# A change to a kernel

A Trainium2 kernel in Tile for eight cores. Each change is traced through the code before it is run; then its result is given, and at the end why.

## The inputs

From the reference program:

~~~python
kernel_name = 'mk_adj_ffn_d1_adj_r2_43191f'
~~~

The reference program's inputs, by name, type and shape, before any split over the cores:

~~~text
x: bfloat16 [2048, 256]
adj: bfloat16 [2048, 2048]
L0_gnn_W_neigh: bfloat16 [256, 256]
L0_gnn_b_neigh: bfloat16 [256]
L0_gnn_W_self: bfloat16 [256, 256]
L0_gnn_b_self: bfloat16 [256]
L0_ffn_Wg: bfloat16 [256, 8]
L0_ffn_bg: bfloat16 [8]
L0_ffn_W1: bfloat16 [8, 256, 1024]
L0_ffn_b1: bfloat16 [8, 1024]
L0_ffn_W2: bfloat16 [8, 1024, 256]
L0_ffn_b2: bfloat16 [8, 256]
~~~

## The kernel

This version passes the check below.

~~~python
import concourse.bass as bass
from concourse import mybir
BF = mybir.dt.bfloat16
F32 = mybir.dt.float32
F32R = mybir.dt.float32r
ALU = mybir.AluOpType
ACT = mybir.ActivationFunctionType
ET = mybir.EngineType
ALL = [list(range(8))]
C0, C1 = 32, 64
H = 2
G4 = 4
EPS = 1e-5
HALF, TAIL = 64, 96
def input_shard_spec():
    rows = (("core_a", "core_b", "hbm"), None)
    return {"x": rows, "adj": rows}
def kernel(tc, ins, outs):
    nc = tc.nc
    V, S, G, T, Y = nc.vector, nc.scalar, nc.gpsimd, nc.tensor, nc.sync
    with tc.sbuf_pool(name="sbuf", bufs=1) as pool, tc.psum_pool(name="psum", bufs=7) as pp, \
            tc.psum_pool(name="psd", bufs=1) as pd:
        PIECES = (HALF, 128 - HALF, TAIL - 64, 64, 128 - TAIL)
        def ps(shape, dt=F32):
            return pp.tile(shape, dt, name="ps", tag="ps")
        def sb(name, shape, dt):
            return pool.tile(shape, dt, name=name)
        hallx = [[sb(f"hall{t}{h}", [128, 8, 128 + 16 * h], BF) for h in range(2)] for t in range(2)]
        hall = [[h[:, :, 0:128] for h in t] for t in hallx]
        xr = [sb("xr0", [128, 8, 2, C0], BF), sb("xr1", [128, 8, 2, C1], BF)]
        yr = [sb(f"yr{c}", [128, h, 256], BF) for c, h in enumerate((2, 2, 1, 1))]
        oall = [sb(f"oall{t}", [p, 8, 256], BF) for t, p in enumerate(PIECES)]
        with tc.collective(replica_groups=ALL, sems=15,
                           shared_outs=hall[0] + hall[1] + [a[:] for a in xr + yr + oall]) as cc, \
                tc.manual_schedule(engines={ET.PE, ET.Activation, ET.DVE, ET.Pool, ET.SP}):
            sems = iter(cc.sems)
            def exchange(dst, src, dep, **kw):
                sem = next(sems)
                inc = cc.remote_dma_broadcast_einops(dst, src, remote_sem=sem, **kw)
                return cc.wait_inc(sem, inc, acquire=[dep])
            xs = [sb(f"xs{t}", [128, 256], BF) for t in range(2)]
            wn = sb("wn", [128, 2, 256], BF)
            Y.dma_start(out=xs[0][:], in_=ins["x"][0:128, :])
            Y.dma_start(out=wn[:], in_=ins["L0_gnn_W_neigh"].rearrange("(t p) d -> p t d", p=128))
            Y.dma_start(out=xs[1][:], in_=ins["x"][128:256, :])
            wg = sb("wg", [128, 2, 8], BF)
            gb, b2, bg = [sb(n, [128, c], BF) for n, c in (("gb", 256), ("b2", 256), ("bg", 8))]
            for b in (gb, b2, bg):
                G.memset(b[:], 0.0)
            b1s = sb("b1s", [8, 128], BF)
            adj = [sb(f"adj{t}", [128, 2048], BF) for t in range(2)]
            def load_adj(t, q0, q1):
                c = slice(q0 * 512, q1 * 512)
                return adj[t][:, c], ins["adj"][t * 128:(t + 1) * 128, c]
            ws = sb("ws", [128, 2, 256], BF)
            for q in ((0, 0, 2), (0, 2, 4)):
                d, a = load_adj(*q)
                Y.dma_start(out=d, in_=a)
            Y.dma_start(out=gb[0:1, :], in_=ins["L0_gnn_b_neigh"][:].unsqueeze(0))
            Y.dma_start(out=gb[1:2, :], in_=ins["L0_gnn_b_self"][:].unsqueeze(0))
            d, a = load_adj(1, 0, 2)
            Y.dma_start(out=d, in_=a)
            Y.dma_start(out=ws[:], in_=ins["L0_gnn_W_self"].rearrange("(t p) d -> p t d", p=128))
            Y.dma_start(out=bg[0:1, :], in_=ins["L0_ffn_bg"][:].unsqueeze(0))
            mine = bass.ds(Y.partition_id(), 1)
            Y.dma_start(out=b2[0:1, :], in_=ins["L0_ffn_b2"][mine, :])
            Y.dma_start(out=b1s[:], in_=ins["L0_ffn_b1"][mine].rearrange("o (t p) -> (o t) p", p=128))
            S.preload_act_table_set("natural_log_exp_and_others")
            epst = sb("epst", [128, 1], F32)
            warm = sb("warm", [128, 512], BF)
            onesm = sb("onesm", [128, 128], BF)
            V.memset(warm[:], 0.0)
            V.memset(epst[:], EPS)
            V.memset(onesm[:], 1.0 / 256)
            ident = sb("ident", [128, 128], BF)
            identf = sb("identf", [128, 128], F32)
            ones = sb("ones", [128, 128], BF)
            tri = sb("tri", [128, 128], BF)
            iot = sb("iot", [128, G4, 16], BF)
            V.memset(ones[:], 1.0)
            mean = sb("mean", [128, 128], BF)
            G.affine_select(out=ident[:], in_=ones[:], compare_op=ALU.is_equal, fill=0.0, base=0,
                            pattern=[[-1, 128]], channel_multiplier=1)
            G.affine_select(out=tri[:], in_=ones[:], compare_op=ALU.is_gt, fill=0.0, base=0,
                            pattern=[[1, 128]], channel_multiplier=-1)
            G.affine_select(out=tri[:], in_=tri[:], compare_op=ALU.not_equal, fill=-256.0, base=0,
                            pattern=[[1, 128]], channel_multiplier=-1)
            G.iota(iot[:], [[16, G4], [1, 16]], base=-256, channel_multiplier=0,
                   allow_small_or_imprecise_dtypes=True)
            G.tensor_copy(identf[:], ident[:])
            G.memset(mean[:], 1.0 / 128)
            for t in range(2):
                V.memset(hallx[t][1][:, :, 128:129], 1.0)
            tie = sb("tie", [128, 8], F32)
            G.iota(tie[:], [[-1, 8]], base=0, channel_multiplier=0, allow_small_or_imprecise_dtypes=True)
            G.tensor_scalar(tie[:], tie[:], 1e-6, None, ALU.mult)
            def rsqrt(dst, var):
                S.activation(dst, var, ACT.Ln, bias=epst[:])
                S.activation(dst, dst, ACT.Exp, scale=-0.5)
            dps = pd.tile([128, 512], F32, name="dps")
            def busy(n, cols=256):
                for _ in range(n):
                    T.matmul(dps[:, 0:cols], warm[:, 0:128], warm[:, 0:cols], start=True, stop=True)
            busy(11)
            def transposed(dst, src, eng):
                p = ps([128, 2, 256], BF)
                for a in range(2):
                    for b in range(2):
                        T.transpose(p[:, b, a * 128:(a + 1) * 128], src[:, a, b * 128:(b + 1) * 128], ident[:])
                eng(dst[:], p[:])
            sta = sb("sta", [128, 2, 6], F32)
            mva = sb("mva", [128, 2, 2], F32)
            rsa = sb("rsa", [128, 2], F32)
            xc = [sb(f"xc{t}", [128, 256], BF) for t in range(2)]
            xcT = [sb(f"xcT{t}", [128, 2, 128], BF) for t in range(2)]
            g = [sb(f"g{t}", [128, 256], BF) for t in range(2)]
            wnT = sb("wnT", [128, 2, 256], BF)
            wsT = sb("wsT", [128, 2, 256], BF)
            w1 = sb("w1", [128, 2, 1024], BF)
            w2 = sb("w2", [128, 8, 256], BF)
            def after(first, *loads):
                for out, in_ in loads:
                    d = Y.dma_start(out=out, in_=in_)
                    tc.add_manual_dep(d.ins, first.ins.name,
                                      mybir.DependencyInfo(mybir.DependencyClass.Sync, mybir.DependencyReason.DATA),
                                      reason="queue order")
            def center(t):
                V.bn_stats(sta[:, t, :], xs[t][:])
                V.bn_aggr(mva[:, t, :], sta[:, t, :])
            def center_c(t):
                V.tensor_scalar(xc[t][:], xs[t][:], mva[:, t, 0:1], None, ALU.subtract)
            def center_s(t):
                rsqrt(rsa[:, t:t + 1], mva[:, t, 1:2])
            def center_t(t):
                p = ps([128, 2, 128], BF)
                for b in range(2):
                    T.transpose(p[:, b, :], xc[t][:, b * 128:(b + 1) * 128], ident[:])
                V.tensor_copy(xcT[t][:], p[:])
            def proj(t):
                for h in range(2):
                    c = slice(h * 128, (h + 1) * 128)
                    p = ps([128, 128])
                    for k in range(2):
                        T.matmul(p[:], xcT[t][:, k, :], wnT[:, k, c], start=k == 0, stop=k == 1)
                    if h:
                        V.tensor_scalar(g[t][:, c], p[:], rsa[:, t:t + 1], None, ALU.mult)
                    else:
                        S.activation(g[t][:, c], p[:], ACT.Copy, scale=rsa[:, t:t + 1])
                    last = exchange(hall[t][h], g[t][:, c], hall[t][h], repeat="R p f -> S p R f")
                return last
            adjT = [sb(f"adjT{t}", [128, 16, 128], BF) for t in range(2)]
            def adj_t(t, b0, b1):
                p = ps([128, b1 - b0, 128], BF)
                for b in range(b0, b1):
                    T.transpose(p[:, b - b0, :], adj[t][:, b * 128:(b + 1) * 128], ident[:])
                return p
            def adj_e(t, b0, p, ev):
                ev(adjT[t][:, b0:b0 + p.shape[1]], p[:])
            def adj_block(t, b0, b1, ev):
                adj_e(t, b0, adj_t(t, b0, b1), ev)
            degs = sb("degs", [128, 5], F32)
            V.memset(degs[:, 4:5], EPS)
            junk = sb("junk", [128, 512], BF)
            def degree(q, eng):
                a, d = adj[0][:, q * 512:(q + 1) * 512], degs[:, q:q + 1]
                if eng is S:
                    S.activation(junk[:], a, ACT.Copy, accum_out=d)
                else:
                    V.tensor_reduce(d, a, axis=mybir.AxisListType.X, op=ALU.add)
            center(0)
            for b in range(2):
                V.tensor_scalar(xc[0][:, b * 128:(b + 1) * 128], xs[0][:, b * 128:(b + 1) * 128], mva[:, 0, 0:1], None,
                                ALU.subtract)
            center_s(0)
            def wn_t(a):
                p = ps([128, 2, 128], BF)
                for b in range(2):
                    T.transpose(p[:, b, :], wn[:, a, b * 128:(b + 1) * 128], ident[:])
                S.copy(wnT[:, :, a * 128:(a + 1) * 128], p[:])
            wn_t(0)
            V.bn_stats(sta[:, 1, :], xs[1][:])
            for b in range(2):
                p = ps([128, 128], BF)
                T.transpose(p[:], xc[0][:, b * 128:(b + 1) * 128], ident[:])
                V.tensor_copy(xcT[0][:, b, :], p[:])
            V.bn_aggr(mva[:, 1, :], sta[:, 1, :])
            wn_t(1)
            center_c(1)
            degree(0, V)
            bias = sb("bias", [128, 256], F32)
            busy(1, 128)
            ag = proj(0)
            center_s(1)
            center_t(1)
            after(ag, (wg[:], ins["L0_ffn_Wg"].rearrange("(t p) e -> p t e", p=128)), load_adj(1, 2, 3), load_adj(1, 3, 4))
            adj0 = adj_t(0, 0, 8)
            degree(1, S)
            adj_e(0, 0, adj0, V.tensor_copy)
            ag = proj(1)
            after(ag, (w1[:], ins["L0_ffn_W1"][mine].rearrange("o (k p) f -> p (o k) f", p=128)),
                  (w2[:], ins["L0_ffn_W2"][mine].rearrange("o (k p) f -> p (o k) f", p=128)))
            adj_block(0, 8, 16, S.copy)
            transposed(wsT, ws, V.tensor_copy)
            degree(2, V)
            bip = ps([128, 256])
            T.matmul(bip[:], ones[:], gb[:], start=True, stop=True)
            S.copy(bias[:], bip[:])
            degree(3, S)
            hs = [sb(f"hs{t}", [128, 256], F32) for t in range(2)]
            rdeg = sb("rdeg", [128, 2], F32)
            hp = [None, None]
            def self_mm(t, add=True):
                hp[t] = ps([128, 256])
                for k in range(2):
                    T.matmul(hp[t][:], xcT[t][:, k, :], wsT[:, k, :], start=k == 0, stop=k == 1)
                if add:
                    self_add(t)
            def self_add(t):
                V.scalar_tensor_tensor(hs[t][:], hp[t][:], rsa[:, t:t + 1], bias[:], ALU.mult, ALU.add)
            def degree_inv(t, *steps):
                d = rdeg[:, t:t + 1]
                for step in steps:
                    if step:
                        V.reciprocal(d, d)
                    elif t:
                        V.tensor_scalar(d, op[1][1][:, 128:129], EPS, None, ALU.add)
                    else:
                        V.tensor_reduce(d, degs[:], axis=mybir.AxisListType.X, op=ALU.add)
            op = [[None, None], [None, None]]
            def nsum(i, half, r0=0, r1=8, cols=(0, 1)):
                for r in range(r0, r1):
                    b = 2 * r + half
                    for h in cols:
                        n = 128 + (i and h)
                        T.matmul(op[i][h][:, 0:n], adjT[i][:, b, :], hallx[half][h][:, r, 0:n],
                                 start=half == 0 and r == 0, stop=half == 1 and r == 7)
            op[0] = [ps([128, 128]) for _ in range(2)]
            nsum(0, 0, 0, 4, cols=(0,))
            adj_block(1, 0, 4, S.copy)
            self_mm(0)
            degree_inv(0, 0, 1)
            nsum(0, 0, 0, 4, cols=(1,))
            nsum(0, 0, 4, 8)
            nsum(0, 1, cols=(0,))
            nsum(0, 1, cols=(1,))
            adj_block(1, 4, 8, S.copy)
            gps = ps([128, 16])
            T.matmul(gps[:, 0:8], onesm[:], wg[:, 0, :], start=True, stop=False)
            T.matmul(gps[:, 0:8], onesm[:], wg[:, 1, :], start=False, stop=True)
            T.matmul(gps[:, 8:16], ones[:], bg[:], start=True, stop=True)
            wgc = sb("wgc", [128, 2, 8], F32)
            bgb = sb("bgb", [128, 8], F32)
            b2b = sb("b2b", [128, 256], F32)
            b1T = sb("b1T", [128, 8], F32)
            x1 = [sb(f"x1{t}", [128, 256], F32) for t in range(2)]
            t1 = [sb(f"t1{t}", [128, 256], F32) for t in range(2)]
            xn = [sb(f"xn{t}", [128, 256], BF) for t in range(2)]
            x1T = [sb(f"x1T{t}", [128, 2, 128], F32) for t in range(2)]
            stb = [sb(f"stb{t}", [128, 2, 6], F32) for t in range(2)]
            mvb = [sb(f"mvb{t}", [128, 2], F32) for t in range(2)]
            rsb = [sb(f"rsb{t}", [128, 1], F32) for t in range(2)]
            lg = [sb(f"lg{t}", [128, 8], F32) for t in range(2)]
            m8 = [sb(f"m8{t}", [128, 8], F32) for t in range(2)]
            mk = [sb(f"mk{t}", [128, 8], BF) for t in range(2)]
            nm = [sb(f"nm{t}", [128, 1], F32) for t in range(2)]
            base = sb("base", [128, 8], BF)
            ex = [sb(f"ex{t}", [128, 8], F32) for t in range(2)]
            sd = [sb(f"sd{t}", [128, G4, 8, 16], BF) for t in range(2)]
            sw = [sb(f"sw{t}", [128, G4, 8, 16], BF) for t in range(2)]
            wb = [sb(f"wb{t}", [128, 8], BF) for t in range(2)]
            em = [sb(f"em{t}", [128, 8], F32) for t in range(2)]
            sm = [sb(f"sm{t}", [128, 1], F32) for t in range(2)]
            swT = [sb(f"swT{t}", [128, G4, 128], BF) for t in range(2)]
            lp = [None, None]
            cp = [None, None]
            cols = [slice(0, 128), slice(128, 256)]
            def neigh(t, h):
                V.scalar_tensor_tensor(t1[t][:, cols[h]], op[t][h][:, 0:128], rdeg[:, t:t + 1], hs[t][:, cols[h]],
                                       ALU.mult, ALU.add)
            def relu_add(t, h):
                V.scalar_tensor_tensor(x1[t][:, cols[h]], t1[t][:, cols[h]], 0.0, xs[t][:, cols[h]], ALU.max, ALU.add)
            def stats(t, h):
                V.bn_stats(stb[t][:, h, :], x1[t][:, cols[h]])
            def stat_v(t):
                V.bn_aggr(mvb[t][:], stb[t][:].rearrange("p h s -> p (h s)"))
            def x1_t(t, ks=(0, 1)):
                for k in ks:
                    p = ps([128, 128])
                    T.transpose(p[:], x1[t][:, k * 128:(k + 1) * 128], identf[:])
                    S.copy(x1T[t][:, k, :], p[:])
            def stat_s(t):
                rsqrt(rsb[t][:], mvb[t][:, 1:2])
            def logits(t, *ks):
                for k in ks:
                    if k == t:
                        lp[t] = ps([128, 8])
                    T.matmul(lp[t][:], x1T[t][:, k, :].bitcast(F32R), wgc[:, k, :].bitcast(F32R), start=k == t, stop=k != t)
            def gate(t):
                V.scalar_tensor_tensor(lg[t][:], lp[t][:], rsb[t][:], bgb[:], ALU.mult, ALU.add)
                V.max(m8[t][:], lg[t][:])
                V.tensor_scalar(mk[t][:], lg[t][:], m8[t][:, 1:2], None, ALU.is_ge)
            def likelihood(t):
                V.tensor_scalar(nm[t][:], m8[t][:, 0:1], -1.0, None, ALU.mult)
                S.activation(ex[t][:], lg[t][:], ACT.Exp, bias=nm[t][:])
            def weight(t, step):
                if step == 0:
                    V.scalar_tensor_tensor(em[t][:], ex[t][:], 1.0, mk[t][:], ALU.mult, ALU.mult, accum_out=sm[t][:])
                elif step == 1:
                    V.reciprocal(sm[t][:], sm[t][:])
                else:
                    V.tensor_scalar(wb[t][:], em[t][:], sm[t][:], None, ALU.mult)
            def scale_slots(t, lo, hi):
                G.tensor_tensor(sw[t][:, lo:hi], sd[t][:, lo:hi],
                                wb[t][:].unsqueeze(1).unsqueeze(3).to_broadcast([128, hi - lo, 8, 16]), ALU.mult)
            def combine_mat(t, lo, hi, eng):
                p = ps([128, hi - lo, 128], BF)
                for i in range(lo, hi):
                    T.transpose(p[:, i - lo, :], sw[t][:, i].rearrange("p e c -> p (e c)"), ident[:])
                eng(swT[t][:, lo:hi], p[:])
            def rank(t):
                cp[t] = ps([128, 16])
                T.matmul(cp[t][:, 0:8], tri[:], mk[t][:], start=True, stop=t == 0)
                if t == 0:
                    T.matmul(cp[t][:, 8:16], ones[:], mk[t][:], start=True, stop=True)
                else:
                    T.matmul(cp[t][:, 0:8], mean[:], base[:], start=False, stop=True)
            def onehot(t, lo, hi, p0=0):
                n, m = hi - lo, 128 - p0
                V.tensor_tensor(sd[t][p0:, lo:hi],
                                iot[p0:, lo:hi, :].unsqueeze(2).to_broadcast([m, n, 8, 16]),
                                cp[t][p0:, 0:8].unsqueeze(1).unsqueeze(3).to_broadcast([m, n, 8, 16]), ALU.is_equal)
            G.memset(sd[1][0:TAIL, 3], 0.0)
            G.memset(sd[0][0:HALF, H:G4], 0.0)
            lim = sb("lim", [128, 2], F32)
            G.memset(lim[:], 64.0 - 256)
            G.memset(lim[0:HALF, 0:1], 32.0 - 256)
            G.memset(lim[0:TAIL, 1:2], 48.0 - 256)
            ov = [sb(f"ov{t}", [128, 9], BF) for t in range(2)]
            I32 = mybir.dt.int32
            nov = sb("nov", [128, 18], F32)
            nmax = sb("nmax", [128, 8], F32)
            imax = sb("imax", [128, 8], mybir.dt.uint32)
            novf = sb("novf", [1, 2], I32)
            f1 = sb("f1", [128, 2, 1024], BF)
            f2 = sb("f2", [128, 8, 256], BF)
            fb1 = sb("fb1", [8, 128], BF)
            fb2 = sb("fb2", [1, 256], BF)
            def overflow(t):
                V.scalar_tensor_tensor(ov[t][:, 0:8], cp[t][:, 0:8], lim[:, t:t + 1], mk[t][:],
                                       ALU.is_ge, ALU.mult, accum_out=ov[t][:, 8:9])
            def load_expert(e):
                e = bass.ds(e, 1)
                Y.dma_start(out=fb1[:], in_=ins["L0_ffn_b1"][e].rearrange("o (t p) -> (o t) p", p=128))
                Y.dma_start(out=fb2[:], in_=ins["L0_ffn_b2"][e, :])
                Y.dma_start(out=f1[:], in_=ins["L0_ffn_W1"][e].rearrange("o (k p) f -> p (o k) f", p=128))
                Y.dma_start(out=f2[:], in_=ins["L0_ffn_W2"][e].rearrange("o (k p) f -> p (o k) f", p=128))
            def overflow_sum():
                p = ps([128, 18])
                T.matmul(p[:, 0:9], ones[:], ov[1][:], start=True, stop=True)
                T.matmul(p[:, 9:18], ones[:], ov[0][:], start=True, stop=False)
                T.matmul(p[:, 17:18], ones[:], ov[1][:, 8:9], start=False, stop=True)
                V.tensor_copy(nov[:], p[:])
                V.tensor_copy(novf[:, 0:1], nov[0:1, 17:18])
                V.tensor_scalar(novf[:, 1:2], nov[0:1, 17:18], 0.0, None, ALU.is_gt)
                V.max(nmax[:], nov[:, 0:8])
                V.max_index(imax[:], nmax[:], nov[:, 0:8])
            def prefetch():
                some = Y.value_load(novf[0:1, 1:2], min_val=0, max_val=1)
                for arm in tc.Switch({ET.SP: some}, 2):
                    if arm:
                        load_expert(Y.value_load(imax[0:1, 0:1], min_val=0, max_val=7))
            xd = [sb("xd0", [128, 8, 2, C0], BF), sb("xd1", [128, 8, 2, C1], BF)]
            def send(i):
                exchange(xr[i][:].rearrange("p r k c -> p r (k c)"), xd[i][:].rearrange("p e k c -> p e (k c)"),
                         xr[i][:], rearrange="R p S f -> S p R f")
            dp1 = [None, None]
            def dispatch1_a():
                for k in range(2):
                    dp1[k] = ps([128, 8, C1])
                    T.matmul(dp1[k][:, :, 0:32], xn[0][:, k * 128:(k + 1) * 128],
                             sd[0][:, H:G4].rearrange("p h e c -> p e h c"), start=True, stop=False)
            def dispatch1_b():
                for h in range(2):
                    for k in ((0, 1), (1, 0))[h]:
                        T.matmul(dp1[k][:, :, h * 32:(h + 1) * 32], xn[1][:, k * 128:(k + 1) * 128],
                                 sd[1][:, h * H:(h + 1) * H].rearrange("p h e c -> p e h c"), start=h == 1, stop=True)
                for k in (1, 0):
                    (V.tensor_copy if k else S.copy)(xd[1][:, :, k, :], dp1[k][:])
                send(1)
            def gate_weights(k):
                V.tensor_tensor(wgc[:, k, :], wg[:, k, :], gps[:, 0:8], ALU.subtract)
            neigh(0, 0)
            relu_add(0, 0)
            neigh(0, 1)
            stats(0, 0)
            relu_add(0, 1)
            gate_weights(0)
            stats(0, 1)
            gate_weights(1)
            stat_v(0)
            V.tensor_tensor(bgb[:], gps[:, 8:16], tie[:], ALU.add)
            x1_t(0, (0,))
            self_mm(1)
            adj_block(1, 8, 10, S.copy)
            x1_t(0, (1,))
            stat_s(0)
            adj_block(1, 10, 14, S.copy)
            adj_block(1, 14, 16, S.copy)
            op[1] = [ps([128, 129]) for _ in range(2)]
            nsum(1, 0, 0, 2, cols=(1,))
            logits(0, 0, 1)
            G.tensor_scalar(xn[0][:], x1[0][:], mvb[0][:, 0:1], rsb[0][:], ALU.subtract, ALU.mult)
            gate(0)
            likelihood(0)
            nsum(1, 0, 2, 5, cols=(1,))
            nsum(1, 1, 0, 5, cols=(1,))
            nsum(1, 0, 5, 7, cols=(1,))
            nsum(1, 1, 5, 7, cols=(1,))
            rank(0)
            nsum(1, 0, 7, 8, cols=(1,))
            nsum(1, 1, 7, 8, cols=(1,))
            nsum(1, 0, 0, 8, cols=(0,))
            onehot(0, 0, H)
            degree_inv(1, 0)
            dp0 = [ps([128, 8, C0]) for _ in range(2)]
            for k in range(2):
                T.matmul(dp0[k][:], xn[0][:, k * 128:(k + 1) * 128],
                         sd[0][:, 0:H].rearrange("p h e c -> p e h c"), start=True, stop=True)
                S.copy(xd[0][:, :, k, :], dp0[k][:])
            nsum(1, 1, 0, 8, cols=(0,))
            weight(0, 0)
            degree_inv(1, 1)
            weight(0, 1)
            neigh(1, 1)
            weight(0, 2)
            relu_add(1, 1)
            neigh(1, 0)
            relu_add(1, 0)
            for h in (1, 0):
                stats(1, h)
            V.tensor_scalar(base[:], cp[0][:, 8:16], float(C0), 0.0, ALU.subtract, ALU.max)
            stat_v(1)
            onehot(0, H, G4, HALF)
            send(0)
            scale_slots(0, 0, H)
            x1_t(1, (1,))
            b2p = ps([128, 256])
            T.matmul(b2p[:], ones[:], b2[:], start=True, stop=True)
            b1p = ps([128, 8], BF)
            T.transpose(b1p[:], b1s[:], ident[0:8, 0:8])
            S.copy(b1T[:], b1p[:])
            S.copy(b2b[:], b2p[:])
            x1_t(1, (0,))
            stat_s(1)
            combine_mat(0, 0, H, S.copy)
            y = [sb(f"y{c}", [128, h, 256], BF) for c, h in enumerate((2, 2, 1, 1))]
            hts = [sb(f"ht{c}", [128, 8, H, 128], BF) for c in range(3)]
            src = [xr[0][:], xr[1][:, :, :, 0:32], xr[1][:, :, :, 32:64]]
            def up(c, f0=0, f1=8):
                for f in range(f0, f1):
                    p = ps([128, H, 128])
                    for k in range(2):
                        T.matmul(p[:], w1[:, k, f * 128:(f + 1) * 128],
                                 src[c][:, :, k, :].rearrange("p s (h c) -> p h s c", h=H), start=k == 0, stop=k == 1)
                    if f not in ((0, 5), (2, 4, 6))[c]:
                        S.activation(hts[c][:, f], p[:], ACT.Relu, bias=b1T[:, f:f + 1])
                    else:
                        V.tensor_scalar(hts[c][:, f], p[:], b1T[:, f:f + 1], 0.0, ALU.add, ALU.max)
            def down(c, y, j0=0, j1=H, mid=None, at=5):
                for j in range(j0, j1):
                    p = ps([128, 256])
                    for f in range(8):
                        if f == at and mid:
                            mid()
                        T.matmul(p[:], hts[c][:, f, j], w2[:, f, :], start=f == 0, stop=f == 7)
                    V.tensor_tensor(y[:, j if c < 2 else 0, :], p[:], b2b[:], ALU.add)
            def up1(g, f0=0, f1=8):
                for f in range(f0, f1):
                    p = ps([128, 128])
                    for k in range(2):
                        T.matmul(p[:], w1[:, k, f * 128:(f + 1) * 128],
                                 src[2][:, :, k, g * 16:(g + 1) * 16], start=k == 0, stop=k == 1)
                    if f % 2:
                        S.activation(hts[2][:, f, g], p[:], ACT.Relu, bias=b1T[:, f:f + 1])
                    else:
                        V.tensor_scalar(hts[2][:, f, g], p[:], b1T[:, f:f + 1], 0.0, ALU.add, ALU.max)
            def back(c):
                exchange(yr[c][:], y[c][:], yr[c][:], rearrange="R (S c) h f -> S (R c) h f")
            def late():
                engines = [ET.PE, ET.Activation, ET.DVE, ET.SP, ET.Pool]
                flag = nc.values_load(novf[0:1, 0:1], engines=engines, min_val=0, max_val=4096)
                with tc.If(flag > 0):
                    wo = [sb(f"wo{t}", [128, 8], F32) for t in range(2)]
                    xnT = sb("xnT", [128, 2, 256], BF)
                    fbT = sb("fbT", [128, 8], F32)
                    hf = sb("hf", [128, 8, 256], BF)
                    idx = sb("idx", [128, 8], F32)
                    first = sb("first", [128, 8], F32)
                    wf = sb("wf", [128, 1], F32)
                    nrest = sb("nrest", [128, 9], F32)
                    resti = sb("resti", [1, 9], I32)
                    dpb = dps[:].bitcast(BF)
                    def act(f, out, p):
                        if f % 2:
                            S.activation(out, p, ACT.Relu, bias=fbT[:, f:f + 1])
                        else:
                            V.tensor_scalar(out, p, fbT[:, f:f + 1], 0.0, ALU.add, ALU.max)
                    def bias_t():
                        T.transpose(dpb[:, 0:8], fb1[:], ident[0:8, 0:8])
                        V.tensor_copy(fbT[:], dpb[:, 0:8])
                    def project(t):
                        p = dps[:, 0:256]
                        T.matmul(p, ones[0:1, :], fb2[:], start=True, stop=False)
                        for f in range(8):
                            T.matmul(p, hf[:, f, t * 128:(t + 1) * 128], f2[:, f, :], start=False, stop=f == 7)
                        return p
                    G.iota(idx[:], [[1, 8]], base=0, channel_multiplier=0, allow_small_or_imprecise_dtypes=True)
                    for k in range(2):
                        T.transpose(dpb[:, k * 128:(k + 1) * 128], xn[1][:, k * 128:(k + 1) * 128], ident[:])
                    V.tensor_copy(xnT[:, :, 128:256], dpb[:, 0:256].rearrange("p (k c) -> p k c", k=2))
                    V.tensor_copy(wf[:], imax[:, 0:1])
                    V.tensor_scalar(first[:], idx[:], wf[:], None, ALU.is_equal)
                    for t in range(2):
                        V.tensor_tensor(wo[t][:], ov[t][:, 0:8], wb[t][:], ALU.mult)
                    V.tensor_tensor(nrest[:, 0:8], nov[:, 0:8], nov[:, 9:17], ALU.add)
                    V.tensor_tensor(idx[:], first[:], nov[:, 0:8], ALU.mult)
                    V.tensor_tensor(nrest[:, 0:8], nrest[:, 0:8], idx[:], ALU.subtract)
                    V.tensor_tensor(nrest[:, 8:9], nov[:, 17:18], nmax[:, 0:1], ALU.subtract)
                    V.tensor_copy(resti[:], nrest[0:1, :])
                    V.scalar_tensor_tensor(idx[:], first[:], 1.0, wo[1][:], ALU.mult, ALU.mult, accum_out=wf[:])
                    V.tensor_tensor(wo[1][:], wo[1][:], idx[:], ALU.subtract)
                    busy(26, 512)
                    bias_t()
                    for h in range(2):
                        for i in range(4):
                            f = 4 * h + i
                            for k in range(2):
                                T.matmul(dps[:, i * 128:(i + 1) * 128], f1[:, k, f * 128:(f + 1) * 128],
                                         xnT[:, k, 128:256], start=k == 0, stop=k == 1)
                        for i in range(4):
                            f = 4 * h + i
                            S.activation(hf[:, f, 128:256], dps[:, i * 128:(i + 1) * 128], ACT.Relu, bias=fbT[:, f:f + 1])
                    V.scalar_tensor_tensor(x1[1][:], project(1), wf[:], x1[1][:], ALU.mult, ALU.add)
                    rest = nc.values_load(resti[0:1, 8:9], engines=engines, min_val=0, max_val=4096)
                    with tc.If(rest > 0):
                        for k in range(2):
                            T.transpose(dpb[:, k * 128:(k + 1) * 128], xn[0][:, k * 128:(k + 1) * 128], ident[:])
                        V.tensor_copy(xnT[:, :, 0:128], dpb[:, 0:256].rearrange("p (k c) -> p k c", k=2))
                        with tc.For_i(0, 8, 1) as e:
                            pairs = nc.values_load(resti[0:1, bass.ds(e, 1)], engines=engines, min_val=0, max_val=4096)
                            with tc.If(pairs > 0):
                                load_expert(e)
                                bias_t()
                                for h in range(4):
                                    for f in (2 * h, 2 * h + 1):
                                        for k in range(2):
                                            T.matmul(dps[:, (f % 2) * 256:(f % 2 + 1) * 256], f1[:, k, f * 128:(f + 1) * 128],
                                                     xnT[:, k, :], start=k == 0, stop=k == 1)
                                    for f in (2 * h, 2 * h + 1):
                                        act(f, hf[:, f], dps[:, (f % 2) * 256:(f % 2 + 1) * 256])
                                for t in range(2):
                                    V.scalar_tensor_tensor(x1[t][:], project(t), wo[t][:, bass.ds(e, 1)], x1[t][:],
                                                           ALU.mult, ALU.add)
            scale_slots(0, H, G4)
            up(0, 0, 2)
            logits(1, 1, 0)
            up(0, 2, 3)
            dispatch1_a()
            G.tensor_scalar(xn[1][:], x1[1][:], mvb[1][:, 0:1], rsb[1][:], ALU.subtract, ALU.mult)
            gate(1)
            overflow(0)
            up(0, 3, 5)
            rank(1)
            onehot(1, 0, 2)
            onehot(1, 2, 3)
            onehot(1, 3, 4, TAIL)
            overflow(1)
            up(0, 5, 8)
            dispatch1_b()
            overflow_sum()
            prefetch()
            likelihood(1)
            for step in range(3):
                weight(1, step)
            scale_slots(1, 0, G4)
            down(0, y[0])
            back(0)
            late()
            o = [sb(f"o{i}", [p, 256], BF) for i, p in enumerate((HALF, 128 - HALF, TAIL, 128 - TAIL))]
            x2 = sb("x2", [128, 256], F32)
            oo = outs[0].rearrange("(r q) d -> q r d", r=8)
            def terms(p, t, blocks, first=False, last=False):
                for n, (i, c, j) in enumerate(blocks):
                    T.matmul(p[:], swT[t][:, i, :], yr[c][:, j, :], start=first and n == 0,
                             stop=last and n == len(blocks) - 1)
            def total(i, p, res, lo, hi):
                V.tensor_tensor(o[i][:], p[lo:hi, :], res[lo:hi, :], ALU.add)
            def share(i, src):
                r0 = sum(PIECES[:i])
                exchange(oall[i][:], src, oall[i][:], repeat="R p f -> S p R f")
                if i != 1:
                    Y.dma_start(out=oo[r0:r0 + PIECES[i]], in_=oall[i][:])
            def store1(h):
                r0, n = HALF, (128 - HALF) // 2
                Y.dma_start(out=oo[r0 + h * n:r0 + h * n + n], in_=oall[1][h * n:h * n + n])
            up(1)
            combine_mat(0, H, G4, S.copy)
            down(1, y[1], 0, 1)
            fp = [ps([128, 256])]
            terms(fp[0], 0, [(0, 0, 0), (1, 0, 1)], first=True, last=True)
            total(0, fp[0], x1[0], 0, HALF)
            share(0, o[0][:])
            V.tensor_tensor(x2[HALF:128, :], fp[0][HALF:128, :], x1[0][HALF:128, :], ALU.add)
            down(1, y[1], 1, 2)
            back(1)
            up1(0)
            combine_mat(1, 0, G4, V.tensor_copy)
            def tile0():
                fp[0] = ps([128, 256])
                terms(fp[0], 0, [(2, 1, 0), (3, 1, 1)], first=True, last=True)
                total(1, fp[0], x2, HALF, 128)
            down(2, y[2], 0, 1, tile0, 4)
            share(1, o[1][:])
            store1(0)
            back(2)
            fp.append(ps([128, 256]))
            terms(fp[1], 1, [(0, 1, 0), (1, 1, 1)], first=True)
            up1(1)
            def tile1():
                terms(fp[1], 1, [(2, 2, 0)], last=True)
                total(2, fp[1], x1[1], 0, TAIL)
            yp = [ps([128, 128]) for _ in range(2)]
            def part(h, f0, f1):
                for f in range(f0, f1):
                    T.matmul(yp[h][:], hts[2][:, f, 1], w2[:, f, h * 128:(h + 1) * 128], start=f == 0, stop=f == 7)
                if f1 == 8:
                    cols = slice(h * 128, (h + 1) * 128)
                    V.tensor_tensor(y[3][:, 0, cols], yp[h][:], b2b[:, cols], ALU.add)
            part(0, 0, 5)
            part(1, 0, 1)
            tile1()
            part(1, 1, 5)
            part(0, 5, 8)
            part(1, 5, 8)
            share(2, o[2][0:TAIL - 64, :])
            store1(1)
            back(3)
            share(3, o[2][TAIL - 64:TAIL, :])
            p = [ps([128, 128]) for _ in range(2)]
            for h in range(2):
                cols = slice(h * 128, (h + 1) * 128)
                T.matmul(p[h][:], identf[TAIL:128, :], x1[1][TAIL:128, cols], start=True, stop=False)
                for i, (c, j) in enumerate(((1, 0), (1, 1), (2, 0))):
                    T.matmul(p[h][:], swT[1][:, i, :], yr[c][:, j, cols], start=False, stop=False)
            for h in range(2):
                cols = slice(h * 128, (h + 1) * 128)
                T.matmul(p[h][:], swT[1][:, 3, :], yr[3][:, 0, cols], start=False, stop=True)
                (S.copy if h else V.tensor_copy)(o[3][:, cols], p[h][TAIL:128, :])
            share(4, o[3][:])
~~~

## The check

Each version is built for the chip and then run in the instruction-level simulator with its race detector on. The run must end, and the outputs must be finite and agree with the reference within bounds. A version can fail by a data race, a semaphore race, a deadlock, NaN or inf, wrong values, a read of memory that it has not written, or a refusal by the build. The simulator fills memory that was never written with NaN and refuses most reads of bytes that still belong to an earlier tile. Tile gives a tile its slot at its first write; tiles of one tag take their slots in the order in which the code first writes them, while other ready work may be reordered; a deadlock over slots is found when the kernel is built. The race detector takes semaphore waits and drains, with what follows from them, as order. Queue order serves between TensorE's matmuls and transposes, except in the row-tile case below; on another engine it does not order a compute instruction's write after an earlier compute instruction's read, whatever the distance. It also counts as data races, when nothing orders them, two engines on one PSUM bank and 32-partition quadrant, reads included; two matmuls from different row tiles of one tiling mode into one bank and quadrant; and two Pool instructions in which different Q7 cores both read or both write the same 16 partitions, the cores being counted from each operand's start partition. A wait on an engine's compute instruction covers its earlier compute instructions. Most reads of SBUF or PSUM bytes last written under another tensor's name are refused, padding included.

## Change 1, to the kernel above

~~~diff
--- before.py
+++ after.py
@@ -196,15 +196,15 @@
             adj0 = adj_t(0, 0, 8)
             degree(1, S)
             adj_e(0, 0, adj0, V.tensor_copy)
+            bip = ps([128, 256])
+            T.matmul(bip[:], ones[:], gb[:], start=True, stop=True)
             ag = proj(1)
+            S.copy(bias[:], bip[:])
             after(ag, (w1[:], ins["L0_ffn_W1"][mine].rearrange("o (k p) f -> p (o k) f", p=128)),
                   (w2[:], ins["L0_ffn_W2"][mine].rearrange("o (k p) f -> p (o k) f", p=128)))
             adj_block(0, 8, 16, S.copy)
             transposed(wsT, ws, V.tensor_copy)
             degree(2, V)
-            bip = ps([128, 256])
-            T.matmul(bip[:], ones[:], gb[:], start=True, stop=True)
-            S.copy(bias[:], bip[:])
             degree(3, S)
             hs = [sb(f"hs{t}", [128, 256], F32) for t in range(2)]
             rdeg = sb("rdeg", [128, 2], F32)
@@ -324,11 +324,12 @@
                     T.matmul(cp[t][:, 8:16], ones[:], mk[t][:], start=True, stop=True)
                 else:
                     T.matmul(cp[t][:, 0:8], mean[:], base[:], start=False, stop=True)
-            def onehot(t, lo, hi, p0=0):
+            def onehot(t, lo, hi, p0=0, eng=V, slot=None):
                 n, m = hi - lo, 128 - p0
-                V.tensor_tensor(sd[t][p0:, lo:hi],
-                                iot[p0:, lo:hi, :].unsqueeze(2).to_broadcast([m, n, 8, 16]),
-                                cp[t][p0:, 0:8].unsqueeze(1).unsqueeze(3).to_broadcast([m, n, 8, 16]), ALU.is_equal)
+                slot = cp[t] if slot is None else slot
+                eng.tensor_tensor(sd[t][p0:, lo:hi],
+                                  iot[p0:, lo:hi, :].unsqueeze(2).to_broadcast([m, n, 8, 16]),
+                                  slot[p0:, 0:8].unsqueeze(1).unsqueeze(3).to_broadcast([m, n, 8, 16]), ALU.is_equal)
             G.memset(sd[1][0:TAIL, 3], 0.0)
             G.memset(sd[0][0:HALF, H:G4], 0.0)
             lim = sb("lim", [128, 2], F32)
@@ -421,6 +422,9 @@
             nsum(1, 1, 7, 8, cols=(1,))
             nsum(1, 0, 0, 8, cols=(0,))
             onehot(0, 0, H)
+            slot0 = sb("slot0", [128, 8], F32)
+            S.copy(slot0[:], cp[0][:, 0:8])
+            onehot(0, H, G4, HALF, G, slot0)
             degree_inv(1, 0)
             dp0 = [ps([128, 8, C0]) for _ in range(2)]
             for k in range(2):
@@ -440,7 +444,6 @@
                 stats(1, h)
             V.tensor_scalar(base[:], cp[0][:, 8:16], float(C0), 0.0, ALU.subtract, ALU.max)
             stat_v(1)
-            onehot(0, H, G4, HALF)
             send(0)
             scale_slots(0, 0, H)
             x1_t(1, (1,))
@@ -450,6 +453,7 @@
             T.transpose(b1p[:], b1s[:], ident[0:8, 0:8])
             S.copy(b1T[:], b1p[:])
             S.copy(b2b[:], b2p[:])
+            dispatch1_a()
             x1_t(1, (0,))
             stat_s(1)
             combine_mat(0, 0, H, S.copy)
@@ -462,7 +466,7 @@
                     for k in range(2):
                         T.matmul(p[:], w1[:, k, f * 128:(f + 1) * 128],
                                  src[c][:, :, k, :].rearrange("p s (h c) -> p h s c", h=H), start=k == 0, stop=k == 1)
-                    if f not in ((0, 5), (2, 4, 6))[c]:
+                    if f not in ((0, 2, 5), (2, 4, 6))[c]:
                         S.activation(hts[c][:, f], p[:], ACT.Relu, bias=b1T[:, f:f + 1])
                     else:
                         V.tensor_scalar(hts[c][:, f], p[:], b1T[:, f:f + 1], 0.0, ALU.add, ALU.max)
@@ -564,17 +568,15 @@
             scale_slots(0, H, G4)
             up(0, 0, 2)
             logits(1, 1, 0)
-            up(0, 2, 3)
-            dispatch1_a()
             G.tensor_scalar(xn[1][:], x1[1][:], mvb[1][:, 0:1], rsb[1][:], ALU.subtract, ALU.mult)
             gate(1)
-            overflow(0)
-            up(0, 3, 5)
+            up(0, 2, 5)
             rank(1)
             onehot(1, 0, 2)
             onehot(1, 2, 3)
             onehot(1, 3, 4, TAIL)
             overflow(1)
+            overflow(0)
             up(0, 5, 8)
             dispatch1_b()
             overflow_sum()
~~~

### Trace

1. The diff, hunk by hunk.
 - a) `bip` (tag `ps`, `[128,256]` fp32, 1 KiB of one bank) is allocated and multiplied before `proj(1)`; `S.copy(bias[:], bip[:])` now follows `proj(1)`.
 - b) `onehot` gains `eng` and `slot`, with defaults V and `cp[t]`.
 - c) New `slot0` `[128,8]` F32 is filled by ScalarE from `cp[0][:, 0:8]`. `onehot(0, H, G4, HALF, G, slot0)` runs on Pool over partitions 64–127 of `sd[0][:, 2:4]`.
 - d) The Vector call `onehot(0, H, G4, HALF)` before `send(0)` is gone.
 - e) `dispatch1_a()` moves ahead of `x1_t(1, (0,))`, so the two `dp1` banks are taken earlier.
 - f) In `up`, f=2 of chunk 0 moves from ScalarE to VectorE.
 - g) `overflow(0)` moves behind `overflow(1)`; `up(0, 2, 5)` is one call.

2. Hunk a: are the operands of `bip` written? `ones` comes from `V.memset(ones[:], 1.0)`. `gb` comes from `G.memset` and two SP DMAs issued before it. `bias` is first read in `self_add`, called from `self_mm(0)` much later. The two `proj(1)` tiles plus `bip` and `adj0` make four tiles at most. `adj0` is released by a VectorE copy and `bip` by ScalarE, whose preceding work is the h=0 `proj` activation. No matmul waits on a later one, so this hunk closes.

3. Hunks c and e, PSUM slots, with seven in the tag. At `dispatch1_a` the long-lived tile is `cp[0]`. `op[1]` is read last by `neigh(1, 0)`, earlier on V. `dp0`, `b2p` and `b1p` are released by S copies already issued. So `dp1[0]` and `dp1[1]` bring the held count to 3.
 - Then `x1_t`, `combine_mat` and `up(0, 0, 2)` use short tiles. At least two slots stay in rotation.
 - `cp[0]` is now held until `overflow(0)`, which sits on V after `overflow(1)` and before the f=5 evacuation of `up(0, 5, 8)`. `rank(1)` precedes both on TensorE and asks for nothing later. The f=2 evacuation falls after `gate(1)` on V, and of the PSUM tiles `gate(1)` reads only `lp[1]`, written by `logits(1, 1, 0)`, issued before `up(0, 2, 5)`. No cycle appears.

4. `dp1` accumulation bits. Each `dp1[k]` is 8×64×4 = 2048 bytes, a whole bank. `dispatch1_a` writes the h=0 columns with `start=True`. `dispatch1_b` adds at h=0 with `start=False`, then starts the h=1 columns. That order is unchanged, and the early start shares its bank with no other tile.

5. Does `dispatch1_a` read written data? `xn[0]` is written by Pool before `gate(0)`. `sd[0][0:64, 2:4]` is zeroed by `G.memset(sd[0][0:HALF, H:G4], 0.0)`, and `sd[0][64:128, 2:4]` by the new Pool `onehot`, ahead of it in the code. `slot0` has all 128 partitions written and is read on 64–127. NaN is excluded here.

6. Legality of the Pool `onehot`. Pool cannot reach PSUM, as the Trainium skill's PSUM page states; the operands here are `iot`, `slot0` and `sd[0]`, all in SBUF, and `slot0` exists for that reason. The access shape `[64, 2, 8, 16]` has the rank that `scale_slots` already uses. Mixed bf16 and fp32 inputs with `is_equal` on this engine are not contradicted by a printed rule; the skill does not say. Values stay the same, since `slot0` is fp32.

7. PSUM bank of `cp[0]`: V reads it in `onehot(0, 0, H)`, then S in the `slot0` copy, then V in `base` and `overflow(0)`. Two engines on one bank of one tensor are serialised by Tile's bank tracking, so the new S read gets waits on both sides.

8. Pool cores: the new instruction starts every operand at partition 64. Counted from the start partition, as the check counts, core 0 takes 64–79, core 1 80–95, core 2 96–111 and core 3 112–127. Instructions starting at 0 give 64–79 to core 4 and so on. The other Pool operands in the kernel all start at partition 0 (`sd[1][0:TAIL, 3]`, `lim[0:HALF, 0:1]`, full tiles), so this offset is new. Is it ordered against its Pool neighbours by a wait?

9. The predecessor is `G.tensor_scalar(xn[0][:], x1[0][:], ...)`: cores 4–7 read `x1[0]` and write `xn[0]` on 64–127. The new `onehot` reads `iot`/`slot0` and writes `sd[0]` there with cores 0–3.
 - Its waits are on `slot0` (S), whose copy waits for `rank(0)` (T) and V's `onehot`, and these for `mk[0]` from `gate(0)`. None of them reads `xn[0]`.
 - The first reader of `xn[0]` is the `dp0` matmul, which comes after `rank(0)` and `nsum(1, 0, 0, 8, cols=(0,))`.
 - Its dependence on `iot` reaches back only to the `G.iota`, far earlier than `xn[0]`; the memset of `sd[0]` covers other partitions.
 - So no printed line makes the `xn[0]` instruction complete first. The Trainium skill's GPSIMD page says consecutive Pool instructions are no barrier between cores, so queue order does not help.

10. The next compute instruction on Pool is `scale_slots(0, 0, H)`: it reads `sd[0][:, 0:2]` (from V) and `wb[0]` (from V), and writes `sw[0]`. V no longer writes the upper slots, and neither `weight(0, 2)` nor the V `onehot` waits for the Pool one. The only nearby consumer of the Pool result is `dispatch1_a` on TensorE, issued later. Different cores again write 64–127 in both, with no shared bytes. Later `scale_slots(0, H, G4)` does read `sd[0][:, 2:4]`, a true dependence, too late to order this pair.

11. Remaining places. `overflow(0)` before `overflow_sum` still fills `ov[0]`. `sd[0][:, 2:4]` still precedes `scale_slots(0, H, G4)`. `up` with f=2 on V computes the same relu. `slot0` adds 32 bytes.

12. Ranking: space, slots and values look sound. The first expected fault is the offset Pool `onehot`, unordered against `xn[0]` before it and `scale_slots(0, 0, H)` after it, with different cores on partitions 64–127. The doubt is whether the builder adds a wait among Pool instructions that the printed lines do not show. The forecast is a reported data race.

Verdict before the run: it fails with a data race (chance of passing: 27 in 100).

### Result

The version was refused by the build.

~~~text
AssertionError: tensor_tensor on nc.gpsimd: is_equal with in0 dt.bfloat16, in1 dt.float32 and out dt.bfloat16 has no Pool-engine datapath: with a floating-point out the Pool engine runs only pow, or add, subtract and mult on floating-point inputs (neuron-cc: NCC_IBIR766 "the Pool engine only supports pow/add/subtract/mult for float TensorTensor", or NCC_IXCG966 / NCC_IXCG083 when in0 is a 32- or 64-bit integer); use nc.vector.tensor_tensor
~~~

## Trying a fix

The build refuses a `tensor_tensor` on `nc.gpsimd`: `is_equal` with `in0` bfloat16, `in1` float32 and a bfloat16 `out`. These are `iot`, `slot0` and `sd[0]` in the added line `onehot(0, H, G4, HALF, G, slot0)`; the helper's `eng.tensor_tensor` call has `ALU.is_equal` as its fourth value. With a floating-point output a Pool `tensor_tensor` runs only pow, or add, subtract and mult on floating-point inputs, so moving the data from PSUM to SBUF removed one obstacle and left the operator. As a `tensor_tensor` the comparison needs VectorE, at a place ahead of the early `dispatch1_a()`, which reads `sd[0][:, H:G4]`. Passing `V` in the added line supplies that, keeps the ScalarE-filled `slot0`, and also removes the offset Pool instruction of steps 8 to 10. The other Pool `tensor_tensor`, in `scale_slots`, uses `mult` on bf16 and needs no change.

~~~diff
--- before.py
+++ after.py
@@ -425,5 +425,5 @@
             slot0 = sb("slot0", [128, 8], F32)
             S.copy(slot0[:], cp[0][:, 0:8])
-            onehot(0, H, G4, HALF, G, slot0)
+            onehot(0, H, G4, HALF, V, slot0)
             degree_inv(1, 0)
             dp0 = [ps([128, 8, C0]) for _ in range(2)]
~~~

VectorE already runs this comparison in `onehot(0, 0, H)`, there with its slots in PSUM. Both SBUF inputs now start at partition 64, hence in one quadrant. VectorE newly waits for ScalarE's `slot0` copy, which needs only `rank(0)`, VectorE's own `onehot(0, 0, H)` before it, and earlier work, so no cycle arises. The remaining risk is a fault hidden behind the refusal, above all in the slots held by `dp1` and `cp[0]`; at most four of seven are counted, so a pass is likely. Chance of passing: 87 in 100.

The patched version was refused by the build.

~~~text
[INTERNAL_ERROR] [NCC_INLA001] Unhandled exception with message: === BIR verification failed ===
Reason: Instruction output is consumed by FP32r matmult I-460 but is not rounded to FP32r
Instruction: I-424
Opcode: TensorTensor
Instruction Source: (TensorTensor: I-424)Source Kernel "test_kernel:timed_kernel"File "kernel.py",line 392
~~~

### A second try, on top of the first

The first fault is gone: the Pool refusal no longer appears, and one it hid now shows. FP32r matmul I-460 consumes the output of TensorTensor I-424, at line 392, which is not rounded to FP32r. Counted from the diff's line numbers, 392 is the body of `gate_weights`. It writes `wgc` as F32, and `logits` reads those bytes through `.bitcast(F32R)`, which rounds nothing. `x1T`, written by `S.copy`, has the same slip. The change touches neither line; likely its reordering or the added `slot0` alters which writer the verification pairs with the matmul. A repair must make writer and reader agree. Reading both operands as F32 does so for all four products, without rounding logits that decide the top two experts; plain fp32 matmuls already occur before `share(4, ...)`.

~~~diff
--- before.py
+++ after.py
@@ -295,5 +295,5 @@
                     if k == t:
                         lp[t] = ps([128, 8])
-                    T.matmul(lp[t][:], x1T[t][:, k, :].bitcast(F32R), wgc[:, k, :].bitcast(F32R), start=k == t, stop=k != t)
+                    T.matmul(lp[t][:], x1T[t][:, k, :], wgc[:, k, :], start=k == t, stop=k != t)
             def gate(t):
                 V.scalar_tensor_tensor(lg[t][:], lp[t][:], rsb[t][:], bgb[:], ALU.mult, ALU.add)
~~~

`logits` holds the only FP32r reads in the kernel, so with both bitcasts gone no instruction output needs that rounding. The shapes, the start flags and the one PSUM tile per `lp[t]` stay as they were, and plain fp32 should not make the expert choice less accurate. The risk left is a race of the reordering, which no run has reached yet. Slots were counted at four of seven, which leaves a pass likely. Chance of passing: 80 in 100.

The patched version passed the check.

The pass confirms that VectorE takes the comparison and that the F32 logits satisfy the build; the patched version was not run on a chip. The patch cures both refusals and gives up the move of this one-hot to Pool. `slot0` stays, though VectorE can read `cp[0]` directly. "Likely its reordering or the added `slot0`" is a guess. That `x1T` has "the same slip" is unproven: the message reports only `wgc`, and both bitcasts went together.

## Why change 1 failed

The first refusal concerns an operation, not an ordering: a Pool `tensor_tensor` with a floating-point output has only the operations that the message lists. Before the change the helper issued on `V` alone, so no comparison of this form reached Pool.

The second refusal has its own rule, as the message puts it for this TensorTensor: an instruction whose output an FP32r matmul consumes must round that output to FP32r. A bitcast of the read only relabels the bytes. The kernel above holds the same write and the same bitcast reads and passes, so these lines alone do not bring the refusal about; what in the reordered version exposed them is not shown by the runs. With both operands read as F32 the demand falls away.

On a chip. The build refuses this version, so no program exists and nothing reaches a chip.

The trace in hindsight. Step 6 stood at the fault and left it. It named the mixed inputs with `is_equal`, but checked only memory and access shape and took the absence of a printed rule for leave to go on. The kernel gave a warning: its only Pool `tensor_tensor`, in `scale_slots`, is `ALU.mult`, while each comparison by `tensor_tensor` runs on `V`. Pool comparisons appear only in `affine_select`.

Steps 8 to 10 forecast a data race between the Pool `onehot` and its neighbours. The build refused that arrangement before the detector could see it, and the patched version no longer has the instruction. Step 8's core count from the start partition is right. Step 12 ranked the possible race above the build's operand check, which comes first. No step looked at the F32R reads in `logits`, which the change does not touch.

To carry over. When an elementwise instruction moves from Vector to Pool, check the ALU operation together with the operand dtypes as well as PSUM access: by the message, a Pool `tensor_tensor` with a floating-point out takes only pow, or add, subtract and mult on floating-point inputs.
